# A change to a kernel

A Trainium2 kernel in raw Bass. Each change is traced through the code before it is run; then its result is given, and at the end why.

## The inputs

From the reference program:

~~~python
kernel_name = 'mk_hybrid_d1_jaxref_r8_484a71'
~~~

The reference program's inputs, by name, type and shape:

~~~text
L0_attn_a_x: float32 [4, 256, 512]
L0_attn_a_w_attn: float32 [1536, 512]
L0_attn_a_w_proj: float32 [512, 512]
L0_attn_a_adapter_wte: float32 [10, 512]
L0_attn_a_gating: float32 [1]
L0_attn_b_in_proj_w: float32 [18560, 512]
L0_attn_b_conv_w: float32 [10240, 1, 4]
L0_attn_b_conv_b: float32 [10240]
L0_attn_b_dt_bias: float32 [128]
L0_attn_b_A_log: float32 [128]
L0_attn_b_D: float32 [128]
L0_attn_b_norm_w: float32 [8192]
L0_attn_b_out_w: float32 [512, 8192]
L0_ffn_weight: float32 [512, 512]
L0_ffn_bias: float32 [512]
L0_ffn_centroids: float32 [64, 512]
L0_ffn_assignments: int32 [512]
~~~

## The kernel

This version passes the check below. Parts that the changes do not touch are left out, as marked.

~~~python
from contextlib import ExitStack
import numpy as np
import concourse.bass as bass
from concourse import mybir
F32 = mybir.dt.float32
F32R = mybir.dt.float32r
BF16 = mybir.dt.bfloat16
I32 = mybir.dt.int32
ALU = mybir.AluOpType
ACT = mybir.ActivationFunctionType
AX = mybir.AxisListType
P = 128
B, T, C = 4, 256, 512
ROWS = B * T
NT = ROWS // P
KT = C // P
EPS = 1e-5
MASKED = -1e30
HEADS, HD = 32, 16
SLOT = 32
HG = HEADS // 4
# ... lines 22 to 26 left out
MH, MP, MN, MG, MK = 128, 64, 128, 8, 4
PAIRS = MH // 2 // MG
NXT = MH * MP // P
GHEADS = MH // MG
BLK = 3 * P
GS = MH * MP // MG
def at_least(engine, semaphore, value):
    if isinstance(value, int) and value <= 0:
        return
    engine.wait_ge(semaphore, value)
def layernorm_stats(nc, dve, x, t, stats, mv, s, base):
    dve.bn_stats(stats[:, t, :], x[:, t, :]).then_inc(s["stat"], 1)
    dve.wait_ge(s["stat"], 2 * (base + t) + 1)
    dve.bn_aggr(mv[:, t, :], stats[:, t, :]).then_inc(s["stat"], 1)
def layernorm_rstd(pool, t, mv, mhalf, s, base):
    pool.wait_ge(s["stat"], 2 * (base + t + 1))
    pool.tensor_scalar(mv[:, t, 1:2], mv[:, t, 1:2], EPS, None, ALU.add).then_inc(s["veps"], 1)
    pool.wait_ge(s["veps"], base + t + 1)
    pool.tensor_tensor(mv[:, t, 1:2], mv[:, t, 1:2], mhalf[:, 0:1], ALU.pow).then_inc(s["rstd"], 1)
    pool.wait_ge(s["rstd"], base + t + 1)
    pool.tensor_scalar(mv[:, t, 0:1], mv[:, t, 0:1], mv[:, t, 1:2], -1.0, ALU.mult, ALU.mult).then_inc(s["shift"], 1)
class Shared:
    pass
def build_layernorm(nc, sh, ctx, tag, bank0, full, into=None):
# ... lines 51 to 54 left out
    ln.mv = ctx.enter_context(nc.sbuf_tensor(tag + "_mv", [P, NT, 2], F32))
    ln.xn = ctx.enter_context(nc.sbuf_tensor(tag + "_xn", [P, 2, C], F32))
# ... lines 57 to 64 left out
    def normalize_act(act, t):
        act.wait_ge(ln.s["shift"], t + 1)
        at_least(act, ln.s["turned"], t - 1)
        act.activation(ln.xn[:, t % 2, :], sh.x[:, t, :], ACT.Identity, scale=ln.mv[:, t, 1:2],
                       bias=ln.mv[:, t, 0:1]).then_inc(ln.s["xn"], 1)
    def turn_pe(pe, t):
        pe.wait_ge(ln.s["xn"], t + 1)
        at_least(pe, ln.s["lo"], t - 1)
# ... lines 73 to 95 left out
        last = pe.matmul(out, ll, rh, start=False, stop=(k == tiles - 1))
    return last
def setup(nc, sh, block, x_in):
# ... lines 99 to 104 left out
    def _(pool):
# ... lines 106 to 109 left out
        pool.affine_select(out=sh.ident[:, :], in_=sh.ident[:, :], compare_op=ALU.not_equal, fill=1.0,
                           base=0, pattern=[[-1, P]], channel_multiplier=1).then_inc(made, 1)
        pool.affine_select(out=sh.mask_qk[:, :], in_=sh.zeros[:, :], compare_op=ALU.is_ge, fill=MASKED,
                           base=0, pattern=[[-1, P]], channel_multiplier=1).then_inc(made, 1)
        pool.affine_select(out=sh.mask_kq[:, :], in_=sh.zeros[:, :], compare_op=ALU.is_ge, fill=MASKED,
                           base=0, pattern=[[1, P]], channel_multiplier=-1).then_inc(made, 1)
# ... lines 116 to 118 left out
def build_attention(nc, sh, ins):
    with ExitStack() as ctx:
        def sb(name, shape, dt=F32):
            return ctx.enter_context(nc.sbuf_tensor("att_" + name, shape, dt))
        sem = lambda name: sh.sem("att_" + name)
        ps, x = sh.ps, sh.x
        q_rows = sb("q_rows", [P, NT, HEADS, SLOT])
        kT = sb("kT", [P, HG, ROWS])
# ... lines 127 to 134 left out
        with inner:
# ... lines 136 to 156 left out
            def _(sp):
                for n, (c, k) in enumerate(chunks):
                    at_least(sp, w_lo_done, n - NRAW + 1)
# ... lines 160 to 186 left out
            def _(act):
# ... lines 188 to 213 left out
                for t in range(NT):
                    if t + 1 < NT:
                        at_least(act, proj, 3 * t)
# ... lines 217 to 235 left out
            def _(dve):
                def rope(t, which, out):
# ... lines 238 to 240 left out
                    co = cos[:, t % 2, :].unsqueeze(1).broadcast_to([P, HEADS, HD])
                    sn = sin[:, t % 2, :].unsqueeze(1).broadcast_to([P, HEADS, HD])
                    dve.wait_ge(proj, 3 * t + which + 1)
                    sc = 0.25 if which == 0 else 1.0
                    dve.scalar_tensor_tensor(out=rot[:, which, :, 0:HD // 2], in0=src[:, :, HD // 2:HD], scalar=-sc,
                                             in1=sn[:, :, 0:HD // 2], op0=ALU.mult, op1=ALU.mult)
                    dve.scalar_tensor_tensor(out=rot[:, which, :, HD // 2:HD], in0=src[:, :, 0:HD // 2], scalar=sc,
                                             in1=sn[:, :, HD // 2:HD], op0=ALU.mult, op1=ALU.mult)
                    dve.scalar_tensor_tensor(out=out, in0=src, scalar=sc, in1=co, op0=ALU.mult, op1=ALU.mult)\
# ... lines 250 to 262 left out
                for t in range(NT):
# ... lines 264 to 273 left out
                    at_least(dve, k_turned, 2 * (t - 1))
                    rope(t, 1, k_rows[:, t % 2, :, 0:HD])
            @block.tensor
            def _(pe):
# ... lines 278 to 293 left out
                def turn_k(t):
                    pe.wait_ge(rope2, 2 * t + 2)
                    for half in range(2):
                        at_least(pe, k_out, 2 * (t - 1) + half + 1)
# ... lines 298 to 323 left out
        units = [(b, hg, half) for b in range(B) for hg in range(HG) for half in range(HALVES)]
# ... lines 325 to 333 left out
        with ExitStack() as inner:
            q_round = inner.enter_context(nc.sbuf_tensor("att_q_round", [P, 2, HG, T], F32R))
            k_round = inner.enter_context(nc.sbuf_tensor("att_k_round", [P, 2, HG, T], F32R))
# ... lines 337 to 340 left out
            def _(act):
                for n in range(4 * B):
                    b = n // 4
                    if n % 4 == 0:
                        at_least(act, scored, HG * HALVES * (b - 1))
                    if n % 4 == 2:
                        act.copy(k_round[:, b % 2, :, :], kT[:, :, b * T:(b + 1) * T]).then_inc(k_rounded, 1)
# ... lines 348 to 351 left out
            def _(dve):
                for u, (b, hg, half) in enumerate(units):
                    dve.wait_ge(scored, u + 1)
                    k0, h0 = 2 * (u % 3), 4 * hg + 2 * half
                    for qt, cols in ((0, slice(0, P)), (1, slice(P, BLK))):
# ... lines 357 to 360 left out
            def _(pe):
                def turn_batch(b):
                    for n in range(4 * b, 4 * b + 4):
                        at_least(pe, q_out, n - 1)
                        turn_q(pe, n // 2, n % 2, ps[:, 6 + n % 2, :]).then_inc(q_turned, 1)
                turn_batch(0)
                for u, (b, hg, half) in enumerate(units):
# ... lines 368 to 370 left out
                    at_least(pe, maxed, u - 2)
                    for s in (2 * half, 2 * half + 1):
                        out, r = ps[:, 2 * (u % 3) + s % 2, :], slice(32 * s, 32 * s + 32)
                        pe.matmul(out[:, 0:P], q_round[r, b % 2, hg, 0:P], k_round[r, b % 2, hg, 0:P],
                                  start=True, stop=False, skip_group_check=True)
                        pe.matmul(out[:, P:BLK], q_round[r, b % 2, hg, P:T], k_round[r, b % 2, hg, :],
                                  start=False, stop=False, skip_group_check=True)
                    for s in (2 * half, 2 * half + 1):
                        last = pe.matmul(diagonals(ps[:, 2 * (u % 3) + s % 2, :]), sh.ident16[:, :],
                                         sh.mask_qk[:, :].unsqueeze(1).broadcast_to([P, 2, P]),
                                         start=False, stop=True, skip_group_check=True)
                    last.then_inc(scored, 1)
                    if hg == HG // 2 and half == 0 and b + 1 < B:
                        turn_batch(b + 1)
        qT = sb("qT", [P, 2, HG, T])
        probs = sb("probs", [P, 2, 4, BLK])
        yT = sb("yT", [P, 2, HG, T])
# ... lines 388 to 399 left out
        scored2, exped, pv, pv_out = sem("scored2"), sem("exped"), sem("pv"), sem("pv_out")
        aux, aux_free = sem("aux_filled"), sem("aux_free")
# ... lines 402 to 404 left out
        NI = B * HG
# ... lines 406 to 408 left out
        for b in range(B):
            t0, t1, i = 2 * b, 2 * b + 1, b * HG
            put(i, ("a_scores", t0))
            put(i + 1, ("a_turn", t0), ("a_scores", t1))
            put(i + 2, ("a_values", t0), ("a_turn", t1))
            put(i + 3, ("a_values", t1))
            put(i + HG + 1, ("y_turn", t0))
            put(i + HG + 2, ("y_turn", t1), ("y_turn2", t0))
            put(i + HG + 3, ("y_turn2", t1), ("project", t0))
            put(i + HG + 4, ("project", t1))
            if b + 1 < B:
                put(i + 5, ("q_turn", t0 + 2))
# ... lines 421 to 432 left out
        def _(sp):
            for k in range(KT):
                at_least(sp, wp_lo, k - 1)
# ... lines 436 to 445 left out
        def _(act):
            for i in range(n_steps):
                if i < NI:
                    act.wait_ge(scored2, i + 1)
                    at_least(act, pv, i - 1)
                    act.activation(probs[:, i % 2, :, :], ps[:, 0:4, 0:BLK], ACT.Exp).then_inc(exped, 1)
                for stage, t in side.get(i, []):
                    if stage == "a_scores":
                        act.wait_ge(aux_free, first_use[(stage, t)] + 1)
                        act.activation(ea[:, t % 2, :, :], ea[:, t % 2, :, :], ACT.Exp,
                                       scale=4.0 / float(np.sqrt(np.float32(C)))).then_inc(a_exp, 1)
        @block.vector
        def _(dve):
            def bank(n):
                return ps[:, 6 + n % 2, :]
            def run(stage, t):
                n = first_use[(stage, t)]
                dve.wait_ge(aux, n + uses[stage])
                if stage == "q_turn":
                    for half in range(2):
                        dve.tensor_copy(qT[:, (t // 2) % 2, 4 * half:4 * half + 4, (t % 2) * P:(t % 2 + 1) * P],
                                        heads_of_bank(bank(n + half))).then_inc(aux_free, 1)
                elif stage == "a_scores":
# ... lines 469 to 471 left out
                    dve.tensor_tensor(ea[:, t % 2, :, :], sc,
                                      am[:, t % 2, :].unsqueeze(2).broadcast_to([P, HEADS, NPRE]),
                                      ALU.subtract).then_inc(aux_free, 1)
                elif stage == "a_turn":
                    dve.tensor_copy(eaT[:, t % 2, :, :], bank(n)[0:8 * NPRE, :].rearrange("p (g c) -> p g c", g=PG))\
                       .then_inc(aux_free, 1)
# ... lines 478 to 481 left out
                    dve.tensor_scalar(asum[:, t % 2, :], asum[:, t % 2, :], gate[:, 0:1], None, ALU.mult)\
                       .then_inc(a_sum, 1)
                elif stage == "a_values":
                    dve.wait_ge(a_sum, 3 * t + 3)
                    dve.tensor_tensor(ya[:, t % 3, :, :], bank(n).rearrange("p (h d) -> p h d", d=HD),
                                      asum[:, t % 2, :].unsqueeze(2).broadcast_to([P, HEADS, HD]),
                                      ALU.mult).then_inc(aux_free, 1)
                elif stage == "y_turn":
                    half_of = [bank(n + half).rearrange("p (h c) -> p h c", c=SLOT) for half in range(2)]
                    hs = [slice(16 * half, 16 * half + 16) for half in range(2)]
                    for half in range(2):
                        dve.reciprocal(rsum[:, t % 2, hs[half]].unsqueeze(2), half_of[half][:, :, HD:HD + 1])\
                           .then_inc(y_inv, 1)
                    dve.wait_ge(y_inv, 2 * t + 2)
                    for half in range(2):
                        dve.tensor_tensor(y[:, t % 2, hs[half], :], half_of[half][:, :, 0:HD],
                                          rsum[:, t % 2, hs[half]].unsqueeze(2).broadcast_to([P, 16, HD]),
                                          ALU.mult).then_inc(aux_free, 1)
                    dve.wait_ge(aux_free, n + 2)
                    dve.tensor_tensor(y[:, t % 2, :, :], y[:, t % 2, :, :], ya[:, t % 3, :, :], ALU.add)\
                       .then_inc(y_ready, 1)
                elif stage == "y_turn2":
# ... lines 504 to 506 left out
                    dve.tensor_tensor(y_lo[:, t % 2, :, :], src, y_hi[:, t % 2, :, :].bitcast(F32), ALU.subtract)\
                       .then_inc(aux_free, 1)
                elif stage == "project":
                    dve.tensor_tensor(x[:, t, :], x[:, t, :], bank(n), ALU.add).then_inc(aux_free, 1)
            run("q_turn", 0)
            run("q_turn", 1)
            for i in range(n_steps):
# ... lines 514 to 516 left out
                if 1 <= i <= NI:
                    dve.wait_ge(pv, i)
                    dve.tensor_copy(yT[:, ((i - 1) // HG) % 2, (i - 1) % HG, :], ps[:, 4 + (i - 1) % 2, 0:T])\
# ... lines 520 to 523 left out
        def _(pe):
            def scores(i):
                b, hg = i // HG, i % HG
                if hg == 0:
                    pe.wait_ge(aux_free, first_use[("q_turn", 2 * b + 1)] + 2)
                at_least(pe, exped, i)
                for s in range(4):
                    out, r = ps[:, s, :], slice(32 * s, 32 * s + 32)
                    pe.matmul(out[:, 0:T], kT[r, hg, b * T:b * T + P], qT[r, b % 2, hg, :],
                              start=True, stop=False, skip_group_check=True)
                    pe.matmul(out[:, T:BLK], kT[r, hg, b * T + P:(b + 1) * T], qT[r, b % 2, hg, P:T],
                              start=False, stop=False, skip_group_check=True)
                for s in range(4):
                    last = pe.matmul(diagonals(ps[:, s, :]), sh.ident16[:, :],
                                     sh.mask_kq[:, :].unsqueeze(1).broadcast_to([P, 2, P]),
                                     start=False, stop=True, skip_group_check=True)
                last.then_inc(scored2, 1)
            def values(i):
                b, hg = i // HG, i % HG
                pe.wait_ge(exped, i + 1)
                at_least(pe, pv_out, i - 1)
                for s in range(4):
                    out, h = ps[32 * s:32 * s + 32, 4 + i % 2, 0:T], 4 * hg + s
                    pe.matmul(out, v[:, 2 * b, h, :], probs[:, i % 2, s, 0:T], start=True, stop=False)
                    last = pe.matmul(out[:, P:T], v[:, 2 * b + 1, h, :], probs[:, i % 2, s, T:BLK],
                                     start=False, stop=True)
                last.then_inc(pv, 1)
            def run(stage, t):
# ... lines 552 to 555 left out
                elif stage == "a_values":
                    pe.wait_ge(aux_free, first_use[("a_turn", t)] + 1)
# ... lines 558 to 561 left out
                elif stage == "project":
                    pe.wait_ge(wp_lo, KT)
                    pe.wait_ge(aux_free, first_use[("y_turn2", t)] + 1)
                for part in range(uses[stage]):
                    at_least(pe, aux_free, n + part - 1)
# ... lines 567 to 605 left out
def build_ffn(nc, sh, ins, tag, out=None):
    with ExitStack() as ctx:
        def sb(name, shape, dt=F32):
            return ctx.enter_context(nc.sbuf_tensor(f"{tag}_{name}", shape, dt))
        sem = lambda name: sh.sem(f"{tag}_{name}")
# ... lines 611 to 616 left out
        bias = sb("bias", [P, C])
# ... lines 618 to 620 left out
        logits_T = sb("logits_T", [NCL, ROWS])
        prob = sb("prob", [P, NT, NCL])
        row = sb("row", [P, 4, NT])
# ... lines 624 to 637 left out
        def _(sp):
# ... lines 639 to 642 left out
            sp.dma_start(bias[:, :], ins["ffn_bias"].partition_broadcast(P)).then_inc(misc, 16)
# ... lines 644 to 649 left out
        def _(pool):
            pool.memset(c_raw[:, :, :], 0.0).then_inc(made, 1)
            pool.iota(cluster_id[:, :], pattern=[[0, 1]], base=0, channel_multiplier=1,
# ... lines 653 to 668 left out
        def _(act):
# ... lines 670 to 684 left out
            act.activation(prob[:, :, :], prob[:, :, :], ACT.Exp, scale=1.0 / TEMPERATURE).then_inc(ex, 1)
            act.wait_ge(masked, 2)
            for t in range(NT):
                at_least(act, summed, t - 1)
                act.activation(bias_hit[:, t % 2, :], bias_m[:, :], ACT.Identity, scale=row[:, 3, t:t + 1])\
                    .then_inc(bias_hit_ready, 1)
        @block.vector
        def _(dve):
# ... lines 693 to 705 left out
            def wide(a):
                return a.unsqueeze(2).broadcast_to([P, NT, NCL])
            dve.wait_ge(turned, 1)
            dve.tensor_reduce(row[:, 0, :], lg, AX.X, ALU.max).then_inc(sm, 1)
            dve.wait_ge(sm, 1)
            dve.tensor_tensor(prob[:, :, :], lg, wide(row[:, 0, :]), ALU.subtract).then_inc(sm, 1)
            dve.wait_ge(ex, 1)
            dve.tensor_reduce(row[:, 1, :], prob[:, :, :], AX.X, ALU.add).then_inc(sm, 1)
            dve.wait_ge(sm, 3)
            dve.reciprocal(row[:, 2, :], row[:, 1, :]).then_inc(sm, 1)
            dve.wait_ge(sm, 4)
            dve.tensor_tensor(prob[:, :, :], prob[:, :, :], wide(row[:, 2, :]), ALU.mult).then_inc(sm, 1)
            dve.wait_ge(sm, 5)
            dve.tensor_reduce(best[:, :], prob[:, :, :].rearrange("p t c -> p c t"), AX.X, ALU.max).then_inc(sm, 1)
            dve.tensor_reduce(row[:, 0, :], prob[:, :, :], AX.X, ALU.max).then_inc(sm, 1)
            dve.wait_ge(sm, 7)
            dve.tensor_scalar(row[:, 3, :], row[:, 0, :], THRESHOLD, None, ALU.is_gt).then_inc(sm, 1)
# ... lines 723 to 730 left out
            dve.tensor_tensor(bias_m[:, :], mask[:, :], bias[:, :], ALU.mult).then_inc(masked, 1)
            dve.wait_ge(masked, 2)
            for t in range(NT):
                hit = row[:, 3, t:t + 1]
                dve.wait_ge(dense, t + 1)
                dve.scalar_tensor_tensor(out=part[:, t % 2, :], in0=ps[:, BANKS[t % 5], :], scalar=hit,
                                         in1=mask[:, :], op0=ALU.mult, op1=ALU.mult).then_inc(dense_read, 1)
# ... lines 738 to 741 left out
        def _(pe):
# ... lines 743 to 749 left out
            def dense_rows(t):
# ... lines 751 to 754 left out
                at_least(pe, dense_read, t - 4)
# ... lines 756 to 783 left out
AUX = ([("out", 0, i) for i in range(2)] + [("cb", b) for b in range(B)] + [("out", 0, i) for i in (2, 3)]
# ... lines 785 to 797 left out
def build_mixer(nc, sh, ins):
    with ExitStack() as ctx:
        def sb(name, shape, dt=F32):
            return ctx.enter_context(nc.sbuf_tensor("mix_" + name, shape, dt))
        sem = lambda name: sh.sem("mix_" + name)
        ps, x = sh.ps, sh.x
        w_stream, wo_stream = ins["w_in_stream"], ins["w_out_T"]
        cum_rows = nc.dram_tensor("cum_rows", (MH, ROWS), F32, kind="Internal").ap()
        xnT_hi = sb("xnT_hi", [P, KT, ROWS], F32R)
        xnT_lo = sb("xnT_lo", [P, KT, ROWS], F32R)
# ... lines 808 to 825 left out
        with ExitStack() as inner:
# ... lines 827 to 830 left out
            head = isb("head", [MH, 3])
            z, e, s1, w2, pl = (isb(n, [MH, ROWS]) for n in ("z", "e", "s1", "w2", "poly"))
            dt, da, cum, ones = (isb(n, [MH, ROWS]) for n in ("dt", "da", "cum", "ones"))
# ... lines 834 to 839 left out
            def _(sp):
                sp.dma_start(wd_raw[:, :, :].rearrange("p k c -> p (k c)"), w_stream[0, :, :]).then_inc(w_in, 16)
                sp.dma_start(head[:, 0:1], ins["dt_bias"].unsqueeze(1)).then_inc(c_in, 16)
                sp.dma_start(head[:, 1:2], ins["A_log"].unsqueeze(1)).then_inc(c_in, 16)
# ... lines 844 to 850 left out
                sp.dma_start(cum_rows, cum[:, :]).then_inc(moved, 16)
# ... lines 852 to 865 left out
            def _(act):
# ... lines 867 to 875 left out
                act.activation(head[:, 2:3], head[:, 1:2], ACT.Exp).then_inc(ex, 1)
                for half in range(2):
                    cols = slice(half * 512, (half + 1) * 512)
                    act.wait_ge(proj, half + 1)
                    act.activation(e[:, cols], ps[:, half, :], ACT.Abs, bias=head[:, 0:1]).then_inc(ex, 1)
                    act.activation(z[:, cols], ps[:, half, :], ACT.Relu, bias=head[:, 0:1]).then_inc(ex, 1)
                act.wait_ge(ex, 5)
                act.activation(e[:, :], e[:, :], ACT.Exp, scale=-1.0).then_inc(ex, 1)
            @block.vector
            def _(dve):
# ... lines 886 to 899 left out
                chained(dve.tensor_tensor(s1[:, :], s1[:, :], e[:, :], ALU.mult))
                chained(dve.tensor_tensor(w2[:, :], s1[:, :], s1[:, :], ALU.mult))
                chained(dve.tensor_scalar(pl[:, :], w2[:, :], 1.0 / 13.0, None, ALU.mult))
                for n in (11, 9, 7, 5, 3):
                    chained(dve.scalar_tensor_tensor(out=pl[:, :], in0=pl[:, :], scalar=1.0 / n, in1=w2[:, :],
                                                     op0=ALU.add, op1=ALU.mult))
                chained(dve.scalar_tensor_tensor(out=pl[:, :], in0=pl[:, :], scalar=1.0, in1=s1[:, :], op0=ALU.add,
                                                 op1=ALU.mult))
                chained(dve.scalar_tensor_tensor(out=dt[:, :], in0=pl[:, :], scalar=2.0, in1=z[:, :], op0=ALU.mult,
                                                 op1=ALU.add))
                chained(dve.tensor_scalar(da[:, :], dt[:, :], head[:, 2:3], -1.0, ALU.mult, ALU.mult))
                dve.wait_ge(made, 1)
                for b in range(B):
                    tb = slice(b * T, (b + 1) * T)
                    chained(dve.tensor_tensor_scan(cum[:, tb], ones[:, tb], da[:, tb], 0.0, ALU.mult, ALU.add))
                for n in range(4):
                    dve.wait_ge(turned, n + 1)
                    dst, scale = ((dt_rows, 1.0), (ncum_rows, -1.0))[n // 2]
                    dve.tensor_scalar(dst[:, 4 * (n % 2):4 * (n % 2) + 4, :],
                                      ps[:, 4 + n, :].rearrange("p (t h) -> p t h", h=MH), scale, None, ALU.mult)
# ... lines 920 to 940 left out
                    for j in range(4):
                        t = 4 * (n % 2) + j
                        last = pe.transpose(ps[:, 4 + n, j * P:(j + 1) * P], src[:, t * P:(t + 1) * P],
                                            sh.ident[:, :])
                    last.then_inc(turned, 1)
        wo_raw = sb("wo_raw", [P, 2, C])
        wo_hi, wo_lo = sb("wo_hi", [P, 4, C], F32R), sb("wo_lo", [P, 4, C], F32R)
        cur = sb("cur", [P, WCOLS])
# ... lines 949 to 955 stand in the diff
        x_dt = sb("x_dt", [P, NT, P])
        gated = sb("gated", [P, 2, ROWS])
        g_hi, g_lo = sb("g_hi", [P, 4, ROWS], F32R), sb("g_lo", [P, 4, ROWS], F32R)
        square = sb("square", [P, ROWS])
        squares = sb("squares", [P, ROWS])
        ones1 = sb("ones1", [P, 1])
        table = sb("table", [P, 1])
        rstd = sb("rstd", [P, NT])
        u = sb("u", [P, NT, C])
        wo_arrived = [sem(f"wo_arrived{n}") for n in range(2)]
        wo_scaled, wo_hi_done, wo_lo_done = sem("wo_scaled"), sem("wo_hi_done"), sem("wo_lo_done")
        spread_in = [sem(f"spread_in{a}") for a in range(2)]
        ones_made, cur_ready = sem("ones_made"), sem("cur_ready")
        tapped, convolved = sem("tapped"), sem("convolved")
        silu_x, silu_g = sem("silu_conv"), sem("silu_gate")
        exped, selected, mixed, y_done = sem("exped"), sem("selected"), sem("mixed"), sem("y_done")
        aux, aux_free, u_read = sem("aux"), sem("aux_free"), sem("u_read")
        y_skip, y_gated, g_hi_done, g_lo_done = sem("y_skip"), sem("y_gated"), sem("g_hi_done"), sem("g_lo_done")
        squared, summed = sem("squared"), sem("squares_summed")
        rstd_done = sem("rstd_done")
        block = ctx.enter_context(nc.Block())
        def n_product(g, item):
            return LEAD + len(NEXT) * g + NEXT.index(item)
        def n_conv(g, item):
            return LEAD - 2 + len(CONVS) * g + CONVS.index(item)
        def n_gate(g, k):
# ... lines 982 to 992 left out
            return n_aux(g, ("out", k0 - 1, 3)) + 1 if k0 else n_aux(g, AUX[0]) - 2
        def aux_bank(at):
            return ps[:, 6 + at % 2, :]
        def aux_of(use):
            return aux_bank(AUX.index(use))
        def over_groups(engine, body):
            body(0, True, False)
# ... lines 1000 to 1007 stand in the diff
        @block.sync
        def _(sp):
            def load_w(n, at):
                at_least(sp, w_lo_done, n - RAW)
                sp.dma_start(w_raw[:, at % RAW, :], w_stream[bass.ds(n, 1), :, :]).then_inc(w_arrived[at % RAW], 16)
            def load_wo(g, k):
                at_least(sp, wo_lo_done, PAIRS * g + k - 1)
                sp.dma_start(wo_raw[:, k % 2, :], wo_stream[bass.ds(PAIRS * g + k, 1), :, :])\
                    .then_inc(wo_arrived[k % 2], 16)
# ... lines 1017 to 1026 stand in the diff
                for k in range(PAIRS):
                    more = not (last and k == PAIRS - 1)
                    mine = w[2 * k:2 * k + 2]
# ... lines 1030 to 1039 stand in the diff
                    load_w(LEAD + len(NEXT) * (g + dg) + j, LEAD + j)
            for n in range(RAW + 1, LEAD + 2):
                load_w(n, n)
            over_groups(sp, body)
        @block.gpsimd
        def _(pool):
            def split_w(n, at, uses):
                if not (isinstance(n, int) and n < 3):
# ... lines 1048 to 1050 left out
                one = ones1[:, 0:1].unsqueeze(2).broadcast_to([P, KT, P])
                pool.tensor_tensor(w_hi[:, at % 2, :, :], raw, one, ALU.mult).then_inc(w_hi_done, 1)
# ... lines 1053 to 1063 left out
            def gate_pair(g, k):
                pair = PAIRS * g + k
                for half in range(2):
# ... lines 1067 to 1069 left out
                    pool.tensor_tensor(gated[:, k % 2, cols], xT[:, k % 2, cols], gated[:, k % 2, cols], ALU.mult)\
# ... lines 1071 to 1073 left out
                    pool.wait_ge(g_hi_done, 2 * pair + half + 1)
                    pool.tensor_tensor(g_lo[:, k % 4, cols], gated[:, k % 2, cols],
                                       g_hi[:, k % 4, cols].bitcast(F32), ALU.subtract).then_inc(g_lo_done, 1)
            def add_square(g, k):
                if k:
                    pool.wait_ge(squared, PAIRS * g + k + 1)
                    pool.tensor_tensor(squares[:, :], squares[:, :], square[:, :], ALU.add).then_inc(summed, 1)
            def group_rstd(g, at):
# ... lines 1082 to 1090 stand in the diff
                    if k:
                        add_square(g, k - 1)
                    elif not first:
# ... lines 1094 to 1103 stand in the diff
            pool.wait_ge(ones_made, 1)
            for n in range(4, LEAD + 2):
                split_w(n, n, raw_uses(n))
            over_groups(pool, body)
            add_square(MG - 1, PAIRS - 1)
            group_rstd(MG - 1, TAIL + 4 + 2)
        @block.scalar
        def _(act):
            def tap0(n_prod, dst, w, bias, half, bank=0):
                act.wait_ge(projected, 2 * (n_prod - 1) + half + 1)
                act.activation(dst[:, half * 512:(half + 1) * 512], ps[:, bank + half, :], ACT.Identity,
                               scale=w, bias=bias).then_inc(tapped, 1)
            def silu_conv(n_cv, dst):
                act.wait_ge(convolved, 6 * (n_cv + 1))
                act.activation(dst, dst, ACT.Silu).then_inc(silu_x, 1)
            def silu_gate(n_prod, dst):
                for half in range(2):
                    act.wait_ge(projected, 2 * (n_prod - 1) + half + 1)
                    act.activation(dst[:, half * 512:(half + 1) * 512], ps[:, half, :], ACT.Silu).then_inc(silu_g, 1)
            def cur_conv(item):
                c = CONVS.index(item)
                return cur[:, c * MK + MK - 1:c * MK + MK], cur[:, len(CONVS) * MK + c:len(CONVS) * MK + c + 1]
            def exps(g, k, a, batches):
# ... lines 1127 to 1138 stand in the diff
                n = PAIRS * g + k + 1
                if not (first and k < 4):
                    act.wait_ge(aux, slots_free(g, k))
                act.wait_ge(wo_arrived[k % 2], 16 * (PAIRS // 2 * g + k // 2 + 1))
                raw = wo_raw[:, k % 2, :]
                act.activation(raw, raw, ACT.Identity, scale=cur_norm[:, k:k + 1]).then_inc(wo_scaled, 1)
                act.wait_ge(wo_scaled, n)
                act.activation(wo_hi[:, k % 4, :], raw, ACT.Identity).then_inc(wo_hi_done, 1)
# ... lines 1147 to 1153 left out
            def square_pair(g, k, first):
# ... lines 1155 to 1159 left out
                else:
                    at_least(act, summed, (PAIRS - 1) * g + k - 1)
                    act.activation(square[:, :], gated[:, k % 2, :], ACT.Square).then_inc(squared, 1)
            def load_exp():
                act.activation(table[:, :], ones1[:, :], ACT.Exp)
            def body(g, first, last):
                act.wait_ge(cur_ready, g + 1)
                for k in range(PAIRS):
                    has_next = not (last and k == PAIRS - 1)
                    buf = (k + 1) % 2
                    if has_next:
                        w, bias = cur_conv(("x", k + 1))
                        tap = lambda half: tap0(n_product(g, ("x", k + 1)), xT[:, buf, :], w, bias, half)
# ... lines 1173 to 1185 left out
                    exps(g, k, 1, range(B))
# ... lines 1187 to 1195 left out
                if not last:
                    for kind, dst in (("b", bT), ("c", cT)):
                        w, bias = cur_conv((kind, 0))
                        for half in range(2):
                            tap0(n_product(g, (kind, 0)), dst, w, bias, half)
                    for kind, dst in (("b", bT), ("c", cT)):
                        silu_conv(n_conv(g, (kind, 0)), dst[:, :])
                    load_exp()
            act.wait_ge(ones_made, 1)
            for n, dst in ((1, bT), (2, cT), (3, xT[:, 0, :])):
# ... lines 1206 to 1208 left out
            for n, dst in ((1, bT[:, :]), (2, cT[:, :]), (3, xT[:, 0, :])):
# ... lines 1210 to 1214 left out
        def _(dve):
            def conv_taps(n_cv, dst, w, half, bank=0):
                dve.wait_ge(tapped, 2 * n_cv + half + 1)
                d = dst[:, half * 512:(half + 1) * 512].rearrange("p (b t) -> p b t", t=T)
                src = ps[:, bank + half, :].rearrange("p (b t) -> p b t", t=T)
                for shift in range(1, MK):
# ... lines 1221 to 1223 left out
                    dve.scalar_tensor_tensor(out=d[:, :, shift:T], in0=src[:, :, 0:T - shift],
                                             scalar=w[:, MK - 1 - shift:MK - shift], in1=d[:, :, shift:T],
                                             op0=ALU.mult, op1=ALU.add).then_inc(convolved, 1)
            def scale_x(before, first_head):
                for half in range(2):
                    dve.wait_ge(aux, before + half + 1)
                    dtb = dt_rows[:, 4 * half:4 * half + 4, bass.ds(first_head, 2)]
                    dve.tensor_tensor(x_dt[:, 4 * half:4 * half + 4, :].rearrange("p t (h c) -> p t h c", c=MP),
                                      aux_bank(half).rearrange("p (t h c) -> p t h c", t=4, c=MP),
                                      dtb.unsqueeze(3).broadcast_to([P, 4, 2, MP]), ALU.mult).then_inc(aux_free, 1)
# ... lines 1234 to 1250 stand in the diff
                dve.tensor_tensor(decay[:, a, :, :], decay[:, a, :, :], cb[:, :, :], ALU.mult).then_inc(mixed, 1)
            def take_cb(g, batches):
                for b in batches:
                    dve.wait_ge(aux, n_aux(g, ("cb", b)) + 1)
                    dve.tensor_copy(cb[:, b, :], aux_of(("cb", b))[:, 0:BLK]).then_inc(aux_free, 1)
            def take_out(before, i, t, fresh):
                dve.wait_ge(aux, before + i + 1)
                if fresh:
                    dve.tensor_copy(u[:, t, :], aux_bank(i)).then_inc(aux_free, 1)
                else:
                    dve.tensor_tensor(u[:, t, :], u[:, t, :], aux_bank(i), ALU.add).then_inc(aux_free, 1)
            def take_outs(g, k, which, first):
                if first and k < 2:
                    return
                if k in (2, 3) and 0 in which and not first:
                    dve.wait_ge(u_read, 2 * g - 3 + k)
                for i in which:
                    take_out(n_aux(g, ("out", k, i)) - i, i, 4 * (k % 2) + i, k in (2, 3))
            def variance(before):
                for half in range(2):
                    dve.wait_ge(aux, before + half + 1)
                    dve.tensor_scalar(rstd[:, 4 * half:4 * half + 4], aux_bank(half)[:, 0:4],
                                      1.0 / GS, EPS, ALU.mult, ALU.add).then_inc(aux_free, 1)
            def add_row(t):
                return dve.scalar_tensor_tensor(out=x[:, t, :], in0=u[:, t, :], scalar=rstd[:, t:t + 1],
                                                in1=x[:, t, :], op0=ALU.mult, op1=ALU.add)
            def add_to_x(g, half, taken):
                dve.wait_ge(rstd_done, g + 1)
                dve.wait_ge(aux_free, taken)
# ... lines 1280 to 1282 left out
            def body(g, first, last):
                if not first:
                    dve.wait_ge(exped, GHEADS * g)
                    dve.wait_ge(wo_scaled, PAIRS * g)
                    dve.wait_ge(convolved, 6 * n_conv(g, CONVS[0]))
                dve.tensor_copy(cur[:, :], consts[:, bass.ds(g, 1), :].rearrange("p a c -> p (a c)"))
                dve.tensor_copy(cur_norm[:, :], norm_w[:, bass.ds(g, 1), :].rearrange("p a k -> p (a k)"))
                dve.tensor_copy(cur_ncum[:, :, :], ncum_rows[:, :, bass.ds(GHEADS * g, GHEADS)]).then_inc(cur_ready, 1)
                dve.wait_ge(cur_ready, g + 1)
# ... lines 1292 to 1298 stand in the diff
                        add_to_x(g - 1, k - 2, n_aux(g, ("out", 1, 3)) + 1)
                    if k == 0:
                        take_outs(g, k, (0, 1), first)
                    if k == 0:
                        take_cb(g, (0, 1))
                    if has_next:
# ... lines 1305 to 1317 stand in the diff
                        dve.wait_ge(aux_free, n_aux(g, ("cb", B - 1)) + 1)
                    mix(g, k, 0)
                    mix(g, k, 1)
                    take_outs(g, k, (2, 3), first)
                    d_col = len(CONVS) * (MK + 1) + k
                    for half in range(2):
                        dve.wait_ge(y_done, 2 * pair + half + 1)
                        cols = slice(half * 512, (half + 1) * 512)
                        dve.scalar_tensor_tensor(out=xT[:, k % 2, cols], in0=xT[:, k % 2, cols],
                                                 scalar=cur[:, d_col:d_col + 1], in1=ps[:, 4 + half, :],
                                                 op0=ALU.mult, op1=ALU.add).then_inc(y_skip, 1)
                if not last:
                    for kind, dst in (("b", bT), ("c", cT)):
                        for half in range(2):
                            conv_taps(n_conv(g, (kind, 0)), dst, cur_w((kind, 0)), half)
                        if kind == "b":
                            scale_x(n_aux(g, ("x", PAIRS - 1, 0)), GHEADS * g + GHEADS)
            for n, dst in ((1, bT), (2, cT), (3, xT[:, 0, :])):
                for half in range(2):
                    conv_taps(n - 1, dst, lead_w[:, (n - 1) * MK:n * MK], half, 2 if n == 2 else 0)
            scale_x(0, 0)
            over_groups(dve, body)
            for t in range(4):
                take_out(TAIL, t, t, False)
            variance(TAIL + 4)
            for t in range(4, NT):
                take_out(TAIL + 2, t, t, False)
                if t == 4:
                    dve.wait_ge(rstd_done, MG)
                add_row(t - 4)
            dve.wait_ge(aux_free, TAIL + 2 + NT)
            for t in range(4, NT):
                add_row(t)
        @block.tensor
        def _(pe):
# ... lines 1353 to 1367 left out
            def turn_x(uses, conv, buf):
                pe.wait_ge(silu_x, conv + 1)
                for half in range(2):
                    at_least(pe, aux_free, uses + half - 1)
# ... lines 1372 to 1376 left out
            def out_rows(uses, pairs, s0, t, wait):
# ... lines 1378 to 1380 left out
                pe.wait_ge(aux_free, uses - 1)
# ... lines 1382 to 1390 left out
            def sum_squares(g, uses):
                pe.wait_ge(summed, (PAIRS - 1) * (g + 1))
                for half in range(2):
                    pe.wait_ge(aux_free, uses + half - 1)
                    for j in range(4):
                        t = 4 * half + j
                        last = pe.matmul(aux_bank(half)[:, j:j + 1], squares[:, t * P:(t + 1) * P],
                                         ones1[:, :], start=True, stop=True)
                    last.then_inc(aux, 1)
            def y_of_pair(g, k, first):
                pair = PAIRS * g + k
                at_least(pe, y_skip, 2 * pair)
# ... lines 1403 to 1415 stand in the diff
                if k == 0:
                    return LEAD_AUX if first else n_aux(g, AUX[0])
                return n_aux(g, ("x", k - 1, 1)) + 1
            def b_dot_c(g):
                pe.wait_ge(silu_x, n_conv(g, CONVS[0]))
                for b in range(B):
# ... lines 1422 to 1430 stand in the diff
                    before[0] = ("conv", n_conv(g - 1, CONVS[-1]))
                for k in range(PAIRS):
                    has_next = not (last and k == PAIRS - 1)
                    if k == 0:
                        out_with(g, k, (0, 1), first)
                    if has_next:
                        next_product(g, ("x", k + 1))
# ... lines 1438 to 1469 left out
def build(nc, ins, out):
    with ExitStack() as ctx:
        sh = Shared()
        sh.enter = ctx.enter_context
        sh.held = []
        def sem(name):
            sh.held.append(nc.alloc_semaphore(name=name))
            return sh.held[-1]
        sh.sem = sem
        sb = lambda name, shape, dt=F32: ctx.enter_context(nc.sbuf_tensor(name, shape, dt))
        sh.ps = ctx.enter_context(nc.psum_tensor("ps", [P, 8, 512], F32))
        sh.x = sb("x", [P, NT, C])
        sh.ident, sh.ident16 = sb("ident", [P, P]), sb("ident16", [P, P], BF16)
        sh.zeros = sb("zeros", [P, P], BF16)
        sh.mask_qk, sh.mask_kq = sb("mask_qk", [P, P], BF16), sb("mask_kq", [P, P], BF16)
        sh.mhalf = sb("minus_half", [P, 1])
        sh.x_arrived = [sh.sem(f"x_arrived{t}") for t in range(NT)]
# ... lines 1487 to 1494 left out
def rope_tables():
    theta = (1.0 / np.float32(10000.0) ** (np.arange(0, HD, 2, dtype=np.float32) / np.float32(HD))).astype(np.float32)
    angle = np.outer(np.arange(T, dtype=np.float32), theta).astype(np.float32)
# ... lines 1498 to 1500 left out
def mixer_arrays(a):
    tiles = a["L0_attn_b_in_proj_w"].reshape(-1, P, KT, P).transpose(0, 3, 2, 1)
    taps = a["L0_attn_b_conv_w"].reshape(-1, P, MK)
    bias = a["L0_attn_b_conv_b"].reshape(-1, P)
# ... lines 1505 to 1507 left out
    columns = lambda tiles_: np.concatenate([taps[t] for t in tiles_] + [bias[t][:, None] for t in tiles_], axis=1)
    skip = np.repeat(a["L0_attn_b_D"].reshape(MG, PAIRS, 2), MP, axis=2)
    consts = np.zeros((MG, P, WCOLS), np.float32)
    for g in range(MG):
# ... lines 1512 to 1514 left out
        consts[g, :, len(CONVS) * (MK + 1):] = skip[g].T
    return {
        "w_in_stream": tiles[order].reshape(len(order), P, KT * P),
        "w_out_T": a["L0_attn_b_out_w"].T.reshape(NXT, P, C),
# ... lines 1519 to 1524 left out
def kernel(**inputs):
    import concourse.bacc as bacc
# ... lines 1527 to 1529 left out
    arrays = {
        "x": a["L0_attn_a_x"].reshape(ROWS, C),
        "w_attn_T": a["L0_attn_a_w_attn"].T,
        "w_proj_T": a["L0_attn_a_w_proj"].T,
        "prefix_T": a["L0_attn_a_adapter_wte"].T.reshape(KT, P, NPRE).transpose(1, 0, 2),
        "gating": a["L0_attn_a_gating"],
        "cos": cos, "sin": sin,
        "w_ffn_T": a["L0_ffn_weight"].T,
        "centroids_T": a["L0_ffn_centroids"].T.reshape(KT, P, NCL).transpose(1, 0, 2),
        "ffn_bias": a["L0_ffn_bias"],
# ... lines 1540 to 1546 stand in the diff
        given["in_" + name] = v
        ins[name] = nc.dram_tensor("in_" + name, v.shape, mybir.dt.from_np(v.dtype), kind="ExternalInput").ap()
    out = nc.dram_tensor("out_rows", (ROWS, C), F32, kind="ExternalOutput").ap()
    build(nc, ins, out)
    r = run_bass_kernel_spmd(nc, [given], core_ids=[0])
    return r.results[0]["out_rows"].reshape(B, T, C)
~~~

## The check

Each version is built for the chip and then run in the instruction-level simulator with its race detector on. The run must end, and the outputs must be finite and agree with the reference within bounds. A version can fail by a data race, a semaphore race, a deadlock, NaN or inf, wrong values, a read of memory that it has not written, or a refusal by the build. The simulator fills memory that was never written with NaN and refuses most reads of bytes that still belong to an earlier tile. The race detector takes semaphore waits and drains, with what follows from them, as order. Queue order serves between TensorE's matmuls and transposes, except in the row-tile case below; on another engine it does not order a compute instruction's write after an earlier compute instruction's read, whatever the distance. It also counts as data races, when nothing orders them, two engines on one PSUM bank and 32-partition quadrant, reads included; two matmuls from different row tiles of one tiling mode into one bank and quadrant; and two Pool instructions in which different Q7 cores both read or both write the same 16 partitions, the cores being counted from each operand's start partition. A wait on an engine's compute instruction covers its earlier compute instructions. Most reads of SBUF or PSUM bytes last written under another tensor's name are refused, padding included.

## Change 1, to the kernel above

~~~diff
--- before.py
+++ after.py
@@ -949,7 +949,7 @@
         cur_norm = sb("cur_norm", [P, PAIRS])
         cur_ncum = sb("cur_ncum", [P, NT, GHEADS])
         bT, cT = sb("bT", [P, ROWS]), sb("cT", [P, ROWS])
-        spread = sb("spread", [P, 2, ROWS])
+        spread = sb("spread", [P, 2, B, BLK])
         cb = sb("cb", [P, B, BLK])
         decay = sb("decay", [P, 2, B, BLK])
         xT = sb("xT", [P, 2, ROWS])
@@ -1000,8 +1000,6 @@
             with engine.Fori(1, MG - 1) as g:
                 body(g, False, False)
             body(MG - 1, False, True)
-        def blocks(ap):
-            return ap.rearrange("p (a c) -> p a c", c=P)
         def ahead(last):
             n = len(items(last))
             return [(0, j) for j in range(2, n)] + ([] if last else [(1, 0), (1, 1)])
@@ -1017,10 +1015,12 @@
             def load_spread(g, k, a):
                 head = GHEADS * g + 2 * k + a
                 at_least(sp, exped, head - 1)
-                sp.dma_start(spread[:, a, :], cum_rows[bass.ds(head, 1), :].broadcast_to([P, ROWS]))\
-                    .then_inc(spread_in[a], 16)
+                row = cum_rows[bass.ds(head, 1), :].broadcast_to([P, ROWS]).rearrange("p (b t) -> p b t", t=T)
+                sp.dma_start(spread[:, a, :, 0:T], row).then_inc(spread_in[a], 16)
+                sp.dma_start(spread[:, a, :, T:BLK], row[:, :, P:T]).then_inc(spread_in[a], 16)
             def body(g, first, last):
                 if first:
+                    load_wo(g, 0)
                     load_spread(g, 0, 0)
                     load_spread(g, 0, 1)
                 w = ahead(last)
@@ -1030,10 +1030,10 @@
                     for dg, j in mine[:1]:
                         load_w(LEAD + len(NEXT) * (g + dg) + j, LEAD + j)
                     if more:
+                        load_wo(g, k + 1)
                         load_spread(g, k + 1, 0)
                     for dg, j in mine[1:]:
                         load_w(LEAD + len(NEXT) * (g + dg) + j, LEAD + j)
-                    load_wo(g, k)
                     if more:
                         load_spread(g, k + 1, 1)
                 for dg, j in w[2 * PAIRS:]:
@@ -1082,9 +1082,20 @@
                 pool.wait_ge(aux_free, at)
                 pool.tensor_tensor(rstd[:, :], rstd[:, :], sh.mhalf[:, 0:1].broadcast_to([P, NT]), ALU.pow)\
                     .then_inc(rstd_done, 1)
+            def causal(g, k, a):
+                for b in range(B):
+                    diag = spread[:, a, b, :].rearrange("p (i c) -> p i c", c=P)[:, 0::2, :]
+                    last = pool.affine_select(out=diag, in_=diag, compare_op=ALU.is_ge, fill=MASKED, base=0,
+                                              pattern=[[0, 2], [1, P]], channel_multiplier=-1)
+                last.then_inc(selected, 1)
             def body(g, first, last):
                 w = ahead(last)
+                if first:
+                    for a in range(2):
+                        pool.wait_ge(spread_in[a], 32)
+                        causal(g, 0, a)
                 for k in range(PAIRS):
+                    more = not (last and k == PAIRS - 1)
                     mine = w[2 * k:2 * k + 2]
                     for dg, j in mine[:1]:
                         split_ahead(g, dg, j)
@@ -1094,10 +1105,18 @@
                         add_square(g - 1, PAIRS - 1)
                     if k == 1 and not first:
                         group_rstd(g - 1, n_aux(g, ("var", 1)) + 1)
+                    if more:
+                        pool.wait_ge(spread_in[0], 32 * (PAIRS * g + k + 2))
                     wo_low(g, k)
+                    if more:
+                        causal(g, k + 1, 0)
                     for dg, j in mine[1:]:
                         split_ahead(g, dg, j)
+                    if more:
+                        pool.wait_ge(spread_in[1], 32 * (PAIRS * g + k + 2))
                     gate_pair(g, k)
+                    if more:
+                        causal(g, k + 1, 1)
                 for dg, j in w[2 * PAIRS:]:
                     split_ahead(g, dg, j)
             pool.memset(ones1[:, :], 1.0).then_inc(ones_made, 1)
@@ -1127,12 +1146,12 @@
                 hc = 2 * k + a
                 if batches[0] == 0:
                     act.wait_ge(selected, GHEADS * g + hc + 1)
+                    at_least(act, y_done, 2 * (PAIRS * g + k))
                 for b in batches:
-                    last = act.activation(decay[:, a, b, 2 * P:BLK], spread[:, a, b * T + P:(b + 1) * T],
-                                          ACT.Exp, bias=cur_ncum[:, 2 * b, hc:hc + 1])
-                    for i in range(2):
-                        diag = decay[:, a, b, i * P:(i + 1) * P]
-                        last = act.activation(diag, diag, ACT.Exp, bias=cur_ncum[:, 2 * b + i, hc:hc + 1])
+                    act.activation(decay[:, a, b, 0:T], spread[:, a, b, 0:T], ACT.Exp,
+                                   bias=cur_ncum[:, 2 * b, hc:hc + 1])
+                    last = act.activation(decay[:, a, b, T:BLK], spread[:, a, b, T:BLK], ACT.Exp,
+                                          bias=cur_ncum[:, 2 * b + 1, hc:hc + 1])
                 if batches[-1] == B - 1:
                     last.then_inc(exped, 1)
             def scale_wo(g, k, first):
@@ -1234,17 +1253,6 @@
             def cur_w(item):
                 c = CONVS.index(item)
                 return cur[:, c * MK:(c + 1) * MK]
-            def causal(g, k, a, first):
-                head = GHEADS * g + 2 * k + a
-                dve.wait_ge(spread_in[a], 16 * (PAIRS * g + k + 1))
-                at_least(dve, y_done, 2 * (PAIRS * g + k))
-                for half in range(2):
-                    last = dve.tensor_tensor(decay[:, a, 2 * half:2 * half + 2, 0:T].rearrange("p b (i c) -> p b i c", c=P),
-                                             spread[:, a, half * 512:(half + 1) * 512]
-                                             .rearrange("p (b i c) -> p b i c", i=2, c=P),
-                                             sh.mask_kq[:, :].unsqueeze(1).unsqueeze(1).broadcast_to([P, 2, 2, P]),
-                                             ALU.min)
-                last.then_inc(selected, 1)
             def mix(g, k, a):
                 head = GHEADS * g + 2 * k + a
                 dve.wait_ge(exped, head + 1)
@@ -1292,7 +1300,6 @@
                 for k in range(PAIRS):
                     has_next = not (last and k == PAIRS - 1)
                     pair = PAIRS * g + k
-                    causal(g, k, 0, first)
                     if k:
                         scale_x(n_aux(g, ("x", k - 1, 0)), GHEADS * g + 2 * k)
                     if not first and k in (2, 3):
@@ -1305,13 +1312,10 @@
                         conv_taps(n_conv(g, ("x", k + 1)), xT[:, (k + 1) % 2, :], cur_w(("x", k + 1)), 0)
                     if k == 0:
                         take_cb(g, (2, 3))
-                        causal(g, k, 1, first)
                     if k == 1 and not first:
                         variance(n_aux(g, ("var", 0)))
                     if has_next:
                         conv_taps(n_conv(g, ("x", k + 1)), xT[:, (k + 1) % 2, :], cur_w(("x", k + 1)), 1)
-                    if k:
-                        causal(g, k, 1, first)
                     if k:
                         take_outs(g, k, (0, 1), first)
                     if k == 0:
@@ -1403,13 +1407,12 @@
                 pe.wait_ge(mixed, GHEADS * g + 2 * k + 2)
                 pe.wait_ge(aux_free, x_ready(g, k, first))
                 for half in range(2):
-                    for a in range(2):
-                        for b in (2 * half, 2 * half + 1):
+                    for b in (2 * half, 2 * half + 1):
+                        for a in range(2):
                             out = ps[64 * a:64 * a + 64, 4 + half, (b % 2) * T:(b % 2 + 1) * T]
-                            m = blocks(decay[:, a, b, :])
-                            pe.matmul(out.rearrange("p (a c) -> p a c", c=P),
-                                      x_dt[:, 2 * b, 64 * a:64 * a + 64], m[:, 0::2, :], start=True, stop=False)
-                            last = pe.matmul(out[:, P:T], x_dt[:, 2 * b + 1, 64 * a:64 * a + 64], m[:, 1, :],
+                            m = decay[:, a, b, :]
+                            pe.matmul(out, x_dt[:, 2 * b, 64 * a:64 * a + 64], m[:, 0:T], start=True, stop=False)
+                            last = pe.matmul(out[:, P:T], x_dt[:, 2 * b + 1, 64 * a:64 * a + 64], m[:, T:BLK],
                                              start=False, stop=True)
                     last.then_inc(y_done, 1)
             def x_ready(g, k, first):
@@ -1422,9 +1425,9 @@
                     at_least(pe, aux_free, n_aux(g, ("cb", b)) - 1)
                     out = aux_of(("cb", b))
                     t0 = b * T
-                    pe.matmul(blocks(out[:, 0:BLK])[:, 0::2, :], bT[:, t0:t0 + P],
-                              blocks(cT[:, t0:t0 + T]), start=True, stop=False, skip_group_check=True)
-                    pe.matmul(out[:, P:2 * P], bT[:, t0 + P:t0 + T], cT[:, t0 + P:t0 + T], start=False, stop=True,
+                    pe.matmul(out[:, 0:T], bT[:, t0:t0 + P], cT[:, t0:t0 + T], start=True, stop=False,
+                              skip_group_check=True)
+                    pe.matmul(out[:, T:BLK], bT[:, t0 + P:t0 + T], cT[:, t0 + P:t0 + T], start=False, stop=True,
                               skip_group_check=True).then_inc(aux, 1)
             def body(g, first, last):
                 if not first:
@@ -1540,7 +1543,7 @@
         "assignments": a["L0_ffn_assignments"],
         **mixer_arrays(a),
     }
-    nc = bacc.Bacc("TRN2", target_bir_lowering=False, num_devices=1)
+    nc = bacc.Bacc("TRN2", target_bir_lowering=False, num_devices=1, dynamic_dma_scratch_size=4096)
     ins, given = {}, {}
     for name, v in arrays.items():
         v = np.ascontiguousarray(v)
~~~

### Trace

1. The diff, hunk by hunk.
- `spread` goes from `[P, 2, ROWS]` to `[P, 2, B, BLK]`: 8192 to 12288 bytes per partition.
- `blocks` is deleted.
- `load_spread` becomes two DMAs on `spread_in[a]`, 16 each. `load_wo` is issued one pair ahead.
- Pool gains `causal`, in place on `spread`, incrementing `selected`, with waits on `spread_in` at multiples of 32.
- `exps` gains a wait on `y_done` and makes two activations per batch from `spread` into `decay`.
- DVE loses `causal` and its three calls.
- `y_of_pair` swaps the `a` and `b` loops and reads `decay` in the layout `[0:T]`, `[T:BLK]`.
- `b_dot_c` writes its bank in the same layout.
- `Bacc` gets `dynamic_dma_scratch_size=4096`.

2. Space. `spread` grows by 4096 bytes. The Trainium skill (SBUF) gives a 16 KiB DMA-descriptor scratch out of 224 KiB; at 4096 it gives back 12288 bytes if the argument sets that carveout. The total cannot be formed from the printed allocations, but the net is a gain of 8192. The carveout serves descriptors made on Pool; every DMA printed here goes out on `sp`. No printed DMA loses ring space.

3. DMA shapes. The source `row` is `[P, 4, 256]` with a partition step of 0 in DRAM, and the destination is `spread[:, a, :, 0:T]`, four runs of 1 KiB. The second moves `[P, 4, 128]` into columns 256 to 383. Together they fill all 384 columns of each `b`, and they do not overlap. Only dim 0 steps partitions on the SBUF side. Per engine that is 8 partitions × 4 runs, far under 65,535 descriptors.

4. Count on `spread_in[a]`. Pair 0 gives 32, and Pool waits 32. In iteration k the wait is `32 * (PAIRS * g + k + 2)` for pair 8g+k+1: g=0, k=0 gives 64; g=3, k=7 gives 32·33 = 1056 for pair 32; the last, g=7, k=6, gives 2048 for pair 63. With k=7 of the last group `more` is false on both SP and Pool.
 Can a later DMA fill an earlier wait? The next load of slot `a` waits for `exped` at `head - 1`, that is, the Exp of `head - 2`, which waited on `selected`, incremented after Pool's 32-multiple wait. No later increment is in flight, so no mixing.

5. `spread` hazards. DMA write, then Pool select after the full count, then ACT read after `selected`, then the next DMA after `exped`. `last.then_inc(selected, 1)` stands on the fourth select and covers the three before it. `selected` runs head 0, 1, then (k+1, 0), (k+1, 1), which matches `GHEADS * g + hc + 1`: head 2 waits for 3. The selects touch different `b`, each in place with one access pattern, all starting at partition 0, so each core stays on its own partitions. Closed.

6. Mask values. `diag` takes blocks 0 and 2 of 3. Columns 0:128 are queries 0..127 against keys 0..127, a diagonal block; 128:256 are the later queries against the same keys, kept whole; 256:384 are queries 128..255 against keys 128..255, diagonal. The select keeps `c - p >= 0` and otherwise fills -1e30, the same expression as `mask_kq`. The old `min` with 0 for kept elements changed nothing as long as `cum` is at most 0, which follows from `da` being `dt` times -exp. Biases: `0:T` takes `cur_ncum` row 2b, `T:BLK` row 2b+1, the key tiles of those blocks. Exp of about -1e30 is 0, finite.

7. Does `cb` agree? The first matmul writes 0:256 as keys 0 × all queries; the second writes 256:384 as keys 1 × later queries with `start=False`. The first cleared the bank's bits, so the second overwrites there, and `take_cb` copies `0:BLK`. `mix` multiplies equal layouts. In `y_of_pair`, `m[:, 0:T]` fills all 256 outputs and `m[:, T:BLK]` adds into 128:256. Right.

8. Accumulation after the loop swap. The order is (b0,a0), (b0,a1), (b1,a0), (b1,a1). The outputs for a=0 and a=1 lie in partitions 0–63 and 64–127, and the Trainium skill (PSUM) makes the clear cover the bank × the quadrants written. The start of (b0,a1) leaves a=0 alone; (b1,a0) clears after (b0,a0) has finished its two matmuls. These are column tiles with full K, not row tiles. `y_done` on the last matmul covers the rest.

9. `decay` overwrite. ACT now writes it first. PE reads of pair k-1 end at `y_done` 2(8g+k), exactly the new wait; `mix` on DVE preceded those reads through `mixed`. `mix` of pair k waits for `exped`. Ordered.

10. What did the removed DVE waits protect? `scale_x` in iteration k overwrites the single `x_dt`, which PE reads in pair k-1, and the removed `causal(g, k, 0, first)` held a wait on `y_done`. Is the write now free to race? The tail of iteration k-1 waits `y_done` at `2 * pair + half + 1`, reaching 2(8g+k-1)+2 = 2(8g+k), the same value. At a group's end `scale_x` follows that tail as well. Closed.

11. `wo_raw`. `load_wo(g, k + 1)` waits `wo_lo_done` at 8g+k, so pair k-1, the previous user of that slot, is finished. k=7 of a middle group loads pair 8g+8 into slot 0, row in range. ACT's wait `16 * (4g + k//2 + 1)` counts loads per slot, unchanged. In total 64 loads, none doubled.

12. Deadlock: SP against Pool. In iteration k SP issues the first weight, `load_wo(k+1)`, `load_spread(k+1,0)`, the second weight, `load_spread(k+1,1)`. Pool splits the first weight, waits `spread_in[0]`, does `wo_low(k)`, `causal(k+1,0)`, splits the second, waits `spread_in[1]`, then `gate_pair(k)` and `causal(k+1,1)`. `load_wo(k+1)` needs only `wo_low(k-1)`, from Pool's previous iteration. `load_spread(k+1,0)` needs Exp (k,0), whose select was issued in iteration k-1 and whose `y_done` is pair k-1. Had `load_wo(k)` stayed behind `load_spread(k+1,1)`, `wo_low(k)` would sit behind Exp (k,1); the move removes that link. No cycle here.

13. Deadlock: ACT. Exp (k,1) now depends on `gate_pair(k-1)`, which waits `g_hi_done` for that pair from ACT, and on `wo_low(k-1)`. If ACT rounded pair k-1 only after Exp (k,1), there would be a cycle. The lines around `exps(g, k, 1, range(B))` are left out. `y_skip` of pair k-1 comes at DVE's tail of iteration k-1, before any mix of k, so DVE and PE add no cycle. The placement of ACT's rounding remains an unseen point; no printed line shows a cycle.

14. First and last trips. At g=0, k=0 the `y_done` target is 0 and `at_least` skips it; Pool's prologue waits 32 twice and serves heads 0 and 1. At a group boundary Exp of the new group follows `cur_ready`, and the cur copies wait `exped` 16g: heads through 16g-1. Pool's early select of head 16g does not use `cur_ncum`, so it may run ahead safely.

15. Weighing. No race, count error or layout mismatch was found. The riskiest new access is the DMA and select rewriting `spread` in place, closed by `at_least(sp, exped, head - 1)` with `act.wait_ge(selected, ...)`; the removed order on `x_dt` is closed by the `y_done` waits at DVE's tail. The residual risks are the unseen ACT order, for a hang, and the space total. The forecast is a pass.

Verdict before the run: it passes the check (chance of passing: 82 in 100).

### Result

The version passed the check. It also gave the right result on a Trainium2 chip.

## Why change 1 passed

A near version produced NaN or inf:

~~~text
NonfiniteError: dt.float32@mix_spread_set:[[2048, 128], [1, 256]]_acted has 1453 nonfinite elements, 4.4342041015625%
~~~

From that version to this one (the hunks that bear on the fault; 5 others are left out):

~~~diff
--- before.py
+++ after.py
@@ -1083,7 +1083,18 @@
                 pool.tensor_tensor(rstd[:, :], rstd[:, :], sh.mhalf[:, 0:1].broadcast_to([P, NT]), ALU.pow)\
                     .then_inc(rstd_done, 1)
+            def causal(g, k, a):
+                for b in range(B):
+                    diag = spread[:, a, b, :].rearrange("p (i c) -> p i c", c=P)[:, 0::2, :]
+                    last = pool.affine_select(out=diag, in_=diag, compare_op=ALU.is_ge, fill=MASKED, base=0,
+                                              pattern=[[0, 2], [1, P]], channel_multiplier=-1)
+                last.then_inc(selected, 1)
             def body(g, first, last):
                 w = ahead(last)
+                if first:
+                    for a in range(2):
+                        pool.wait_ge(spread_in[a], 32)
+                        causal(g, 0, a)
                 for k in range(PAIRS):
+                    more = not (last and k == PAIRS - 1)
                     mine = w[2 * k:2 * k + 2]
                     for dg, j in mine[:1]:
@@ -1095,16 +1106,19 @@
                     if k == 1 and not first:
                         group_rstd(g - 1, n_aux(g, ("var", 1)) + 1)
+                    if more:
+                        pool.wait_ge(spread_in[0], 32 * (PAIRS * g + k + 2))
                     wo_low(g, k)
+                    if more:
+                        causal(g, k + 1, 0)
                     for dg, j in mine[1:]:
                         split_ahead(g, dg, j)
+                    if more:
+                        pool.wait_ge(spread_in[1], 32 * (PAIRS * g + k + 2))
                     gate_pair(g, k)
+                    if more:
+                        causal(g, k + 1, 1)
                 for dg, j in w[2 * PAIRS:]:
                     split_ahead(g, dg, j)
             pool.memset(ones1[:, :], 1.0).then_inc(ones_made, 1)
-            pool.memset(past[:, :], 1.0).then_inc(past_made, 1)
-            pool.wait_ge(past_made, 1)
-            diagonal = past[:, :].rearrange("p (a c) -> p a c", c=P)[:, 0::2, :]
-            pool.affine_select(out=diagonal, in_=diagonal, compare_op=ALU.is_ge, fill=0.0, base=0,
-                               pattern=[[0, 2], [1, P]], channel_multiplier=-1).then_inc(past_made, 1)
             pool.wait_ge(ones_made, 1)
             for n in range(4, LEAD + 2):
@@ -1132,11 +1146,11 @@
                 hc = 2 * k + a
                 if batches[0] == 0:
-                    act.wait_ge(spread_in[a], 16 * (PAIRS * g + k + 1))
+                    act.wait_ge(selected, GHEADS * g + hc + 1)
                     at_least(act, y_done, 2 * (PAIRS * g + k))
                 for b in batches:
-                    act.activation(decay[:, a, b, 0:T], spread[:, a, b * T:(b + 1) * T],
-                                   ACT.Exp, bias=cur_ncum[:, 2 * b, hc:hc + 1])
-                    last = act.activation(decay[:, a, b, T:BLK], spread[:, a, b * T + P:(b + 1) * T],
-                                          ACT.Exp, bias=cur_ncum[:, 2 * b + 1, hc:hc + 1])
+                    act.activation(decay[:, a, b, 0:T], spread[:, a, b, 0:T], ACT.Exp,
+                                   bias=cur_ncum[:, 2 * b, hc:hc + 1])
+                    last = act.activation(decay[:, a, b, T:BLK], spread[:, a, b, T:BLK], ACT.Exp,
+                                          bias=cur_ncum[:, 2 * b + 1, hc:hc + 1])
                 if batches[-1] == B - 1:
                     last.then_inc(exped, 1)
@@ -1243,11 +1257,9 @@
                 head = GHEADS * g + 2 * k + a
                 dve.wait_ge(exped, head + 1)
-                dve.scalar_tensor_tensor(out=decay[:, a, :, :], in0=decay[:, a, :, :], scalar=1.0, in1=cb[:, :, :],
-                                         op0=ALU.min, op1=ALU.mult).then_inc(mixed, 1)
+                dve.tensor_tensor(decay[:, a, :, :], decay[:, a, :, :], cb[:, :, :], ALU.mult).then_inc(mixed, 1)
             def take_cb(g, batches):
                 for b in batches:
                     dve.wait_ge(aux, n_aux(g, ("cb", b)) + 1)
-                    dve.tensor_tensor(cb[:, b, :], aux_of(("cb", b))[:, 0:BLK], past[:, :], ALU.mult)\
-                        .then_inc(aux_free, 1)
+                    dve.tensor_copy(cb[:, b, :], aux_of(("cb", b))[:, 0:BLK]).then_inc(aux_free, 1)
             def take_out(before, i, t, fresh):
                 dve.wait_ge(aux, before + i + 1)
~~~

The easiest place to break is the exponential where the query is earlier than its key. There the exponent is `spread` plus `cur_ncum`: the cumulative value at the query minus that at the key. `da` is `dt` times minus an exponential, so `cum` falls with time, and for a query earlier than its key the difference is positive and can be large. Exp of it overflows.

The line that prevents this is Pool's `affine_select` with `fill=MASKED` on the two diagonal blocks, ahead of Exp; `act.wait_ge(selected, GHEADS * g + hc + 1)` makes ACT wait for it. Exp then sees about -1e30 and gives 0.

The near version has no select on `spread`. For `spread`, ACT waits only for `spread_in[a]`, and it applies Exp to raw rows. It meant to repair this afterwards: `op0=ALU.min` with 1.0 caps the value, and `past` zeroes `cb`. Algebraically that suffices, but the infinity already exists as ACT's output. The message names `mix_spread_set`, a pattern of 256 columns and `_acted`, which fits the `0:T` activation, with 1453 nonfinite elements. The check names NaN or inf as a failure, and the message shows that one on the way counts, even if a later instruction would remove it.

The trace in hindsight. The forecast was right. Step 6 decided it: the fill goes in before Exp, so masked elements become 0, finite; it did not work out that unmasked ones overflow, which the near version's run shows.

Step 12 is false at "Had `load_wo(k)` stayed behind `load_spread(k+1,1)`, `wo_low(k)` would sit behind Exp (k,1); the move removes that link". The diff shows the old `load_wo(g, k)` ahead of `load_spread(g, k + 1, 1)` and behind `load_spread(g, k + 1, 0)`, so the link was to Exp (k,0). The move does not remove it either: Pool now waits for `spread_in[0]` of pair k+1 before `wo_low(g, k)`. The slip does not change the forecast.

Step 13 rested on left-out lines for ACT's order, and step 2 on the meaning of the scratch argument. The pass settles both doubts: no hang, and the build found the space. The chip run also gave the right result.

To carry over. When a causal mask is moved around an exponential of differences of a falling cumulative sum, check that the masked elements are filled before the Exp: a cap or zero applied afterwards leaves an infinity on the way, which this check refuses.
